# A change to a kernel

A Trainium2 kernel in raw Bass. Each change is traced through the code before it is run; then its result is given, and at the end why.

## The inputs

From the reference program:

~~~python
kernel_name = 'mk_adj_ffn_d1_adj_256_64fb1c'
~~~

The reference program's inputs, by name, type and shape:

~~~text
x: float32 [8, 2048, 256]
adj: int32 [8, 2048, 2048]
L0_gnn_W: float32 [512, 256]
L0_gnn_b: float32 [256]
L0_ffn_W_fx: float32 [512, 256]
L0_ffn_b_fx: float32 [512]
L0_ffn_W_x: float32 [512, 256]
L0_ffn_b_x: float32 [512]
L0_ffn_W_slice: float32 [64, 64]
L0_ffn_b_slice: float32 [64]
L0_ffn_temperature: float32 [1, 8, 1, 1]
L0_ffn_hy_in_w: float32 [1168, 512]
L0_ffn_hy_conv_w: float32 [640, 3]
L0_ffn_hy_conv_b: float32 [640]
L0_ffn_hy_dt_bias: float32 [8]
L0_ffn_hy_A_log: float32 [8]
L0_ffn_hy_D: float32 [8]
L0_ffn_hy_fcD_w: float32 [8, 512]
L0_ffn_hy_norm_w: float32 [512]
L0_ffn_hy_out_w: float32 [512, 512]
L0_ffn_out_w: float32 [256, 512]
L0_ffn_out_b: float32 [256]
~~~

## The kernel

This version passes the check below. Parts that the changes do not touch are left out, as marked.

~~~python
from contextlib import ExitStack
import concourse.bass as bass
from concourse import mybir
F32 = mybir.dt.float32
BF16 = mybir.dt.bfloat16
I32 = mybir.dt.int32
U32 = mybir.dt.uint32
ALU = mybir.AluOpType
ACT = mybir.ActivationFunctionType
AX_X = mybir.AxisListType.X
P = 128
B, N, C = 8, 2048, 256
H, HP, G = 8, 64, 64
DI = H * HP
NS = 64
CONV = DI + 2 * NS
K3 = 3
S = 25
TILES = N // P
PAIRS = TILES // 2
SEG = 8
NSEG = N // SEG
CAND = S + 1
TOP = 32
ROWS = N + 1
LN_EPS = 1e-5
BIG = 3.0e38
TOTAL = B * TILES
LAG = TILES + 4
def adj_ffn(nc, x, adj, gnn_w, gnn_b, wfx_t, b_fx, w_x, b_x, wslice_t, b_slice, temperature,
            in_w_t, conv_w, conv_b, dt_bias, a_log, d_skip, fcd_t, norm_w, hyout_t, out_w_t, out_b, out):
    x_rows = x.rearrange("b n c -> (b n) c")
    out_rows = out.rearrange("b n c -> (b n) c")
    adj_rows = adj.rearrange("b n m -> (b n) m")
    tables = [nc.dram_tensor(f"normed_table{j}", (ROWS, C), F32, kind="Internal").ap() for j in range(2)]
    x2_rows = nc.dram_tensor("x2_rows", (B * N, C), F32, kind="Internal").ap()
    turned = nc.dram_tensor("turned_weights", (B * N, DI), F32, kind="Internal").ap()
    with ExitStack() as ctx:
        def sb(name, shape, dt=F32):
            return ctx.enter_context(nc.sbuf_tensor("sb_" + name, shape, dt))
        def sem(name):
            return ctx.enter_context(nc.semaphore(name))
        bank = [ctx.enter_context(nc.psum_tensor(f"bank{i}", [P, 512], F32)) for i in range(8)]
# ... lines 44 to 76 left out
        w_out = sb("w_out", [P, 4, C])
# ... lines 78 to 144 left out
        ot_pair = sb("ot_pair", [P, 4, P])
        mix = sb("mix", [P, 4, C])
# ... lines 147 to 194 left out
        norm_used = sem("norm_used")
# ... lines 196 to 199 left out
        swcur_free = sem("swcur_free")
        final_psum = sem("final_psum")
        out_ready = sem("out_ready")
# ... lines 203 to 210 left out
        z_used = sem("z_used")
        scanned = sem("scanned")
        xs_copied = sem("xs_copied")
        mix2_psum = sem("mix2_psum")
        mix_half = sem("mix_half")
        sums_opened = sem("sums_opened")
        v3_ready = sem("v3_ready")
# ... lines 218 to 224 left out
        spread_copied = sem("spread_copied")
# ... lines 226 to 235 left out
        mix_psum = sem("mix_psum")
        mix_ready = sem("mix_ready")
        N_WEIGHTS = 20
        N_SLICE_LOADS = 7
        block = ctx.enter_context(nc.Block())
        def exists(m):
            return not isinstance(m, int) or 0 <= m < TOTAL
        def pairs(eng, b, start, pair, *flags):
            with eng.Fori(start, PAIRS - 2) as i:
                pair(b, i, 1, *flags)
            pair(b, PAIRS - 2, 2, *flags)
            pair(b, PAIRS - 1, 0, *flags)
        def over_batches(eng, pair):
            pair(0, 0, 1, False, False)
            pairs(eng, 0, 1, pair, False, False)
            for i in range(2):
                pair(1, i, 1, False, True)
            pairs(eng, 1, 2, pair, True, False)
            with eng.Fori(2, B - 1) as b:
                for i in range(2):
                    pair(b, i, 1, True, True)
                pairs(eng, b, 2, pair, True, False)
            for i in range(2):
                pair(B - 1, i, 0, True, True)
            with eng.Fori(2, PAIRS - 3) as i:
                pair(B - 1, i, 0, True, False)
            for i in range(PAIRS - 3, PAIRS):
                pair(B - 1, i, 0, True, False)
        def over_batches_by_table(eng, pair):
            pair(0, 0, 1, False, 0)
            pairs(eng, 0, 1, pair, False, 0)
            with eng.Fori(0, 2) as i:
                pair(1, i, 1, False, 1)
            pairs(eng, 1, 2, pair, True, 1)
            with eng.Fori(0, (B - 4) // 2) as j:
                for own in range(2):
                    pairs(eng, 2 * j + 2 + own, 0, pair, True, own)
            pairs(eng, B - 2, 0, pair, True, 0)
            with eng.Fori(0, PAIRS - 3) as i:
                pair(B - 1, i, 0, True, 1)
            for i in range(PAIRS - 3, PAIRS):
                pair(B - 1, i, 0, True, 1)
        def to_normalise(p, s, prepare):
            if prepare == 2:
                return [(slot, p + PAIRS + s) for slot in range(2)]
            return [(s, p + PAIRS)] if prepare else []
        @block.sync
        def _(sp):
# ... lines 284 to 329 left out
            ):
                sp.dma_start(dst, src).then_inc(weights_landed, 16)
            for m in range(1, 6):
                sp.wait_ge(adj_used, m)
                sp.dma_start(adj_t[:, :], adj_rows[m * P:(m + 1) * P, :]).then_inc(adj_landed, 16)
            def load_to_finish(m, s, loads):
                sp.wait_ge(swcur_free, m + 1)
                sp.wait_ge(swt_stored[s], 16 * loads + 16)
                sp.dma_start(sw_cur[:, s, :], turned[bass.ds(m * P, P), :]).then_inc(swcur_landed[s], 16)
                sp.wait_ge(out_ready, m + 1)
                sp.wait_ge(x2_stored[s], 16 * loads + 16)
                sp.dma_start(x2_back[:, s, :], x2_rows[bass.ds(m * P, P), :]).then_inc(x2_landed[s], 16)
            def store_finished(m, s):
                sp.wait_ge(out_ready, m + 3)
                sp.dma_start(out_rows[bass.ds(m * P, P), :], out_t[:, s, :]).then_inc(out_stored[s], 16)
            def pair(b, i, prepare, finish, own):
                p = b * PAIRS + i
                for s in range(2):
                    n = 2 * p + s
                    sp.wait_ge(xn_free, n + 1)
                    sp.wait_ge(table_stored[s], 16 * (p + 2))
                    sp.dma_start(xn_t[:, s, :], tables[own][bass.ds((2 * i + s) * P, P), :]).then_inc(xn_landed[s], 16)
                    if exists(n + 1):
                        sp.wait_ge(x_free, n + 1)
                        sp.dma_start(x_t[:, 1 - s, :], x_rows[bass.ds((n + 1) * P, P), :]
                                     ).then_inc(x_landed[1 - s], 16)
                    for slot, q in to_normalise(p, s, prepare):
                        sp.wait_ge(normed_ready, 2 * q + slot - 1)
                        sp.dma_start(ln_x[:, slot, :], x_rows[bass.ds((2 * q + slot) * P, P), :]
                                     ).then_inc(lnx_landed[slot], 16)
                    if finish:
                        load_to_finish(n - LAG, s, p - LAG // 2 + 1)
                    for slot, q in to_normalise(p, s, prepare):
                        row = (2 * i + s if prepare == 1 else 2 * (i + s) + slot) * P
                        sp.wait_ge(normed_ready, 2 * q + slot + 1)
                        sp.dma_start(tables[1 - own][bass.ds(row, P), :], ln_out[:, slot, :]
                                     ).then_inc(table_stored[slot], 16)
                    sp.wait_ge(x2_ready, n + 1)
                    sp.dma_start(x2_rows[bass.ds(n * P, P), :], x2[:, s, :]).then_inc(x2_stored[s], 16)
                    if finish:
                        store_finished(n - LAG, s)
                    if exists(n + 6):
                        sp.wait_ge(adj_used, n + 6)
                        sp.dma_start(adj_t[:, :], adj_rows[bass.ds((n + 6) * P, P), :]).then_inc(adj_landed, 16)
# ... lines 374 to 386 left out
            for s in range(2):
                sp.wait_ge(out_stored[s], 16 * (TOTAL // 2 + 1))
                sp.wait_ge(table_stored[s], 16 * (TOTAL // 2 + 1))
                sp.wait_ge(swt_stored[s], 16 * (TOTAL // 2 + 1))
                sp.wait_ge(x2_stored[s], 16 * (TOTAL // 2 + 1))
            sp.wait_ge(zero_rows_stored, 32)
        @block.gpsimd
        def _(pool):
            steps = [0]
            def stepped(ins):
                steps[0] += 1
                ins.then_inc(const_step, 1)
            def wait_steps():
                pool.wait_ge(const_step, steps[0])
            stepped(pool.memset(ident[:, :], 0.0))
            stepped(pool.memset(shift[:, :, :], 0.0))
# ... lines 403 to 418 left out
            def diagonal(view, base, pattern, fill=1.0):
                stepped(pool.affine_select(out=view, in_=view, compare_op=ALU.not_equal, fill=fill, base=base,
                                           pattern=pattern, channel_multiplier=1))
# ... lines 422 to 438 left out
            def pair(b, i, prepare, finish, own):
                p = b * PAIRS + i
                for s in range(2):
                    n = 2 * p + s
                    pool.wait_ge(table_stored[0], 16 * (PAIRS * (b + 1) + 1))
                    pool.wait_ge(table_stored[1], 16 * (PAIRS * (b + 1) + 1))
                    pool.wait_ge(gather_free, n + 1)
                    pool.wait_ge(indices_ready, n + 1)
                    pool.sem_inc(gathers_begun, 1)
                    for k in range(S):
                        pool.indirect_dma_start(
                            out=gathered[:, s, k * C:(k + 1) * C], out_offset=None, in_=tables[own],
                            in_offset=bass.IndirectOffsetOnAxis(ap=indices[:, s, k:k + 1], axis=0),
                        ).then_inc(rows_gathered[s], 16)
            over_batches_by_table(pool, pair)
        @block.vector
        def _(v):
            def ln1_stats(s, loads):
                v.wait_ge(lnx_landed[s], 16 * loads)
                v.bn_stats(stats1[:, s, :], ln_x[:, s, :])
                v.drain()
                v.bn_aggr(mv1[:, s, :], stats1[:, s, :]).then_inc(ln1_var_ready, 1)
            def make_keys(m):
                v.wait_ge(bits_psum, m + 1)
                v.scalar_tensor_tensor(out=keys[:, :], in0=bank[7][:, C:2 * C], scalar=0.0, in1=seg_base[:, :],
                                       op0=ALU.is_gt, op1=ALU.mult)
                v.drain()
                v.tensor_tensor(keys[:, :], keys[:, :], bank[7][:, C:2 * C], ALU.add).then_inc(keys_ready, 1)
            def top32(*jobs):
                for r in range(TOP // 8):
                    v.drain()
                    for best, values in jobs:
                        v.max(best[:, 8 * r:8 * r + 8], values)
                    if r < TOP // 8 - 1:
                        v.drain()
                        for best, values in jobs:
                            v.match_replace(values, best[:, 8 * r:8 * r + 8], values, 0.0)
# ... lines 476 to 492 left out
            def table_indices(s):
                v.tensor_scalar(indices[:, s, 0:S], first[:, 0:S], -1.0, float(N), ALU.mult, ALU.add
                                ).then_inc(indices_ready, 1)
            def maximum_floor(s):
                v.tensor_scalar(floor[:, s:s + 1], first[:, S:S + 1], 0.0, -BIG, ALU.is_gt, ALU.mult)
# ... lines 498 to 551 left out
            v.sem_inc(setup_done, 1)
            def finish_tile(m, s, q):
                v.wait_ge(x2_landed[s], 16 * (q + 1))
                v.wait_ge(out_stored[s], 16 * (q + 1))
                v.wait_ge(final_psum, m + 1)
                v.tensor_tensor(out_t[:, s, :], x2_back[:, s, :], bank[7][:, 0:C], ALU.add).then_inc(out_ready, 1)
            def head_maxima(m):
                v.wait_ge(logits_psum, m + 1)
                v.tensor_reduce(head_max[:, :], bank[5][:, :].rearrange("p (h g) -> p h g", h=H), AX_X, ALU.max)
                v.drain()
                v.tensor_scalar(head_neg[:, :], head_max[:, :], -1.0, None, ALU.mult).then_inc(max_ready, 1)
            def slice_weights(m):
                v.wait_ge(exp_ready, m + 1)
                v.reciprocal(head_rec[:, :], head_sum[:, :])
                v.drain()
                v.tensor_tensor(sw[:, :].rearrange("p (h g) -> p h g", h=H),
                                expo[:, :].rearrange("p (h g) -> p h g", h=H),
                                head_rec[:, :].unsqueeze(2).to_broadcast([P, H, G]), ALU.mult
                                ).then_inc(sw_ready, 1)
            def add_norm(m):
                v.wait_ge(norm_psum, m + 1)
                v.tensor_tensor(norm_sum[:, :], norm_sum[:, :], bank[6][:, 508:512], ALU.add).then_inc(norm_used, 1)
            def pair(b, i, prepare, finish, mixing):
                p = b * PAIRS + i
                for s in range(2):
                    n = 2 * p + s
                    v.wait_ge(rows_gathered[s], 16 * S * (p + 1))
                    if exists(n + 2):
                        table_indices(s)
                    v.tensor_reduce(agg[:, :], gathered[:, s, :].rearrange("p (k c) -> p c k", k=S), AX_X, ALU.max
                                    ).then_inc(gather_free, 1)
                    v.drain()
                    v.tensor_scalar(agg_f[:, :], agg[:, :], floor[:, s:s + 1], None, ALU.max).then_inc(agg_ready, 1)
                    if mixing:
                        mix_steps(b, i, s, 0)
                    if exists(n - 1):
                        head_maxima(n - 1)
                    for slot, q in to_normalise(p, s, prepare):
                        ln1_stats(slot, q + 1)
                    if exists(n + 4):
                        make_keys(n + 4)
                    if exists(n + 2):
                        maximum_floor(s)
                    if exists(n + 4):
                        top32(by_segment, by_column)
                    elif exists(n + 3):
                        top32(by_column)
                    if mixing:
                        mix_steps(b, i, s, 1)
                    if exists(n - 1):
                        slice_weights(n - 1)
                    v.wait_ge(x_landed[s], 16 * (p + 1))
                    v.wait_ge(x2_stored[s], 16 * (p + 1))
                    v.wait_ge(gnn_psum, n + 1)
                    v.scalar_tensor_tensor(out=x2[:, s, :], in0=bank[4][:, 0:C], scalar=0.0, in1=x_t[:, s, :],
                                           op0=ALU.max, op1=ALU.add).then_inc(x2_ready, 1)
                    v.drain()
                    v.bn_stats(stats2[:, :], x2[:, s, :]).then_inc(x_free, 1)
                    v.drain()
                    v.bn_aggr(mv2[:, :], stats2[:, :]).then_inc(ln2_var_ready, 1)
                    if exists(n + 4):
                        unpack_segments()
                    if finish and exists(n - LAG):
                        finish_tile(n - LAG, s, p - LAG // 2)
                    if exists(n - 1):
                        add_norm(n - 1)
                    if mixing:
                        mix_steps(b, i, s, 2)
            def copy_sums(done):
                v.drain()
                v.tensor_copy(snorm[:, :], norm_sum[:, :])
                v.drain()
                v.memset(norm_sum[:, :], 0.0)
                v.wait_ge(sums_psum, done)
                v.tensor_copy(tok_sum[:, 1, :], bank[1][:, :]).then_inc(sums_copied, 1)
            def slice_tokens(done):
                by_head = "p (h c) -> p h c"
                v.wait_ge(slices_psum, done)
                v.tensor_scalar(den[:, :], bank[6][0:G, 0:H], 1e-5, None, ALU.add)
                v.tensor_tensor(u[:, :].rearrange(by_head, h=H), bfx[:, :].rearrange(by_head, h=H),
                                bank[6][0:G, 0:H].unsqueeze(2).to_broadcast([G, H, HP]), ALU.mult)
                v.drain()
                v.reciprocal(rden[:, :], den[:, :])
                v.tensor_tensor(u[:, :], u[:, :], bank[2][0:G, :], ALU.add)
                v.drain()
                v.tensor_tensor(u[:, :].rearrange(by_head, h=H), u[:, :].rearrange(by_head, h=H),
                                rden[:, :].unsqueeze(2).to_broadcast([G, H, HP]), ALU.mult).then_inc(u_ready, 1)
            def conv_taps(done):
                v.wait_ge(v_psum, done)
                taps = conv_bc[:, :].rearrange("p (c k) -> p k c", k=K3)
                for k in range(K3):
                    v.tensor_tensor(v3[:, k, 0:DI], bank[2][0:G, :], taps[:, k, 0:DI], ALU.mult)
                    last = v.tensor_tensor(v3[:, k, DI:CONV], bank[6][0:G, 0:2 * NS], taps[:, k, DI:CONV], ALU.mult)
                last.then_inc(v3_ready, 1)
            def decays(done):
                v.wait_ge(softplus_parts, done)
                v.scalar_tensor_tensor(out=dt_v[:, :], in0=dt_y[:, :], scalar=0.0, in1=dt_l[:, :],
# ... lines 649 to 657 left out
                v.tensor_tensor(z_r, z_r, bank[2][0:G, :], ALU.mult).then_inc(z_used, 1)
            def conv_silu(done):
                v.wait_ge(conv_exp, done)
                v.tensor_scalar(xbc[:, :], xbc[:, :], 1.0, None, ALU.add)
                v.drain()
                v.reciprocal(xbc[:, :], xbc[:, :])
                v.drain()
                v.tensor_tensor(xbc[:, 0:DI], xbc[:, 0:DI], bank[2][:, :], ALU.mult)
                v.tensor_tensor(xbc[:, DI:CONV], xbc[:, DI:CONV], bank[6][:, 0:2 * NS], ALU.mult
                                ).then_inc(xbc_ready, 1)
            def scan_decays(done):
                v.wait_ge(spread_psum, done)
                v.tensor_tensor_scan(prod, bank[2][:, :], delta[:, :, :].rearrange("p h t -> p (h t)"),
                                     0.0, ALU.mult, ALU.add).then_inc(scanned, 1)
            def mixing_weights(done):
                prod3 = prod.rearrange("p (h t) -> p h t", h=H)
                dt_col = bank[6][:, 256:256 + H]
# ... lines 675 to 685 left out
            def gate(done):
# ... lines 687 to 694 left out
                v.drain()
                v.tensor_tensor_reduce(out=ysq, in0=yg, in1=yg, scale=1.0, scalar=0.0,
                                       op0=ALU.mult, op1=ALU.add, accum_out=ss[:, :]).then_inc(ss_ready, 1)
                v.wait_ge(rs_ready, done)
                v.tensor_scalar(yg, yg, rs[:, 1:2], None, ALU.mult).then_inc(yg_ready, 1)
            def pair_outputs(done):
                v.wait_ge(ot_psum, done)
                ot = bank[2][:, 0:4 * G].rearrange("p (m g) -> p m g", m=4)
                v.tensor_copy(ot_pair[0:G, :, 0:G], ot[0:G])
                v.tensor_copy(ot_pair[G:P, :, G:P], ot[G:P]).then_inc(ot_ready, 1)
            def keep_mix(done):
                v.wait_ge(mix2_psum, done)
                v.tensor_copy(mix[:, 2:4, :], bank[2][:, :].rearrange("p (m c) -> p m c", m=2)
                              ).then_inc(mix_ready, 1)
            steps = {(0, 2): (copy_sums,), (1, 0): (slice_tokens,), (1, 1): (conv_taps,), (1, 2): (decays,),
                     (2, 0): (conv_silu,), (2, 1): (scan_decays,), (2, 2): (mixing_weights,), (3, 0): (gate,),
                     (3, 1): (pair_outputs,), (3, 2): (keep_mix,)}
            def mix_steps(b, i, s, point):
                for step in steps.get((2 * i + s, point), ()):
                    step(b)
            over_batches(v, pair)
            head_maxima(TOTAL - 1)
            slice_weights(TOTAL - 1)
            add_norm(TOTAL - 1)
            for m in range(TOTAL - LAG, TOTAL - TILES):
                finish_tile(m, m % 2, m // 2)
            for at in sorted(steps):
                for step in steps[at]:
                    step(B)
            with v.Fori((TOTAL - TILES) // 2, TOTAL // 2) as q:
                for s in range(2):
                    finish_tile(2 * q + s, s, q)
        @block.scalar
        def _(act):
            def normalise(dst, src, mv, part, ready):
                nc.scalar.activation(part[:, 0:1], mv[:, 1:2], ACT.Ln, bias=eps_col[:, 0:1])
                nc.scalar.activation(part[:, 2:3], mv[:, 0:1], ACT.Copy, scale=-1.0)
                act.drain()
                nc.scalar.activation(part[:, 1:2], part[:, 0:1], ACT.Exp, scale=-0.5)
                act.drain()
                nc.scalar.activation(part[:, 3:4], part[:, 2:3], ACT.Identity, scale=part[:, 1:2])
                act.drain()
                nc.scalar.activation(dst, src, ACT.Identity, scale=part[:, 1:2], bias=part[:, 3:4]
                                     ).then_inc(ready, 1)
            def normalise1(m, s, q):
                act.wait_ge(table_stored[s], 16 * (q + 1))
                act.wait_ge(ln1_var_ready, m + 1)
                normalise(ln_out[:, s, :], ln_x[:, s, :], mv1[:, s, :], rstd1, normed_ready)
            def make_mask(m):
                act.wait_ge(adj_landed, 16 * (m + 1))
                if not isinstance(m, int) or m > 0:
                    act.wait_ge(bits_psum, m)
                nc.scalar.activation(mask[:, :], adj_t[:, :], ACT.Sign).then_inc(adj_used, 1)
                act.drain()
                nc.scalar.activation(mask[:, :], mask[:, :], ACT.Square).then_inc(masked, 1)
            def exponentials(m):
                act.wait_ge(max_ready, m + 1)
                for h in range(H):
                    cols = slice(h * G, (h + 1) * G)
                    last = nc.scalar.activation(expo[:, cols], bank[5][:, cols], ACT.Exp, bias=head_neg[:, h:h + 1],
                                                accum_out=head_sum[:, h:h + 1])
                last.then_inc(exp_ready, 1)
            def keep_turned(m, s, q):
                act.wait_ge(swt_stored[s], 16 * (q + 1))
                act.wait_ge(swt_psum, m + 1)
                nc.scalar.activation(swt_out[:, s, :], bank[3][:, :], ACT.Copy).then_inc(swt_kept, 1)
                act.wait_ge(swt_kept, m + 3)
                act.dma_start(turned[bass.ds(m * P, P), :], swt_out[:, s, :]).then_inc(swt_stored[s], 16)
# ... lines 763 to 772 left out
            def pair(b, i, prepare, finish, mixing):
                p = b * PAIRS + i
                for s in range(2):
                    n = 2 * p + s
                    if mixing:
                        mix_steps(b, i, s, 0)
                    if exists(n - 1):
                        exponentials(n - 1)
                    for slot, q in to_normalise(p, s, prepare):
                        normalise1(2 * q + slot, slot, q)
                    act.wait_ge(h_psum, n + 1)
                    nc.scalar.activation(h_t[:, :, :], bank[3][:, :].rearrange("p (m c) -> p m c", m=4), ACT.Copy
                                         ).then_inc(h_ready, 1)
                    if exists(n + 5):
                        make_mask(n + 5)
                    if mixing:
                        mix_steps(b, i, s, 1)
                    if exists(n - 1):
                        keep_turned(n - 1, 1 - s, p - 1 + s)
                    act.wait_ge(ln2_var_ready, n + 1)
                    normalise(xn2[:, s, :], x2[:, s, :], mv2, rstd2, xn2_ready)
                    act.wait_ge(xn2t_psum, n + 1)
                    nc.scalar.activation(xn2_t[:, :, :], bank[4][:, C:2 * C].rearrange("p (m c) -> p m c", m=2),
                                         ACT.Copy).then_inc(xn2t_ready, 1)
                    if mixing:
                        mix_steps(b, i, s, 2)
            def copy_sums(done):
                act.wait_ge(sums_psum, done)
                nc.scalar.activation(tok_sum[:, 0, :], bank[0][:, :], ACT.Copy).then_inc(sums_copied, 1)
            def copy_u(done):
                act.wait_ge(ut_psum, done)
                nc.scalar.activation(u_t[:, :, :], bank[6][:, 0:4 * G].rearrange("p (m g) -> p m g", m=4), ACT.Copy
                                     ).then_inc(ut_ready, 1)
            def softplus(done):
# ... lines 807 to 815 left out
                act.drain()
                nc.scalar.activation(dt_l[:, :], dt_a[:, :], ACT.Ln, bias=ones_col[0:G, 0:1]
                                     ).then_inc(softplus_parts, 1)
                act.wait_ge(log_decay_ready, done)
                nc.scalar.activation(decay[:, :], log_decay[:, :], ACT.Exp).then_inc(decay_ready, 1)
            def conv_exps(done):
                act.wait_ge(conv_psum, done)
                nc.scalar.activation(xbc[:, 0:DI], bank[2][:, :], ACT.Exp, scale=-1.0)
                nc.scalar.activation(xbc[:, DI:CONV], bank[6][:, 0:2 * NS], ACT.Exp, scale=-1.0
                                     ).then_inc(conv_exp, 1)
            def copy_bc(done):
                act.wait_ge(spread_psum, done)
                nc.scalar.activation(bc_t, bank[6][0:G, 0:2 * P], ACT.Copy).then_inc(spread_copied, 1)
            def copy_xs(done):
                act.wait_ge(gram_psum, done)
                nc.scalar.activation(xs_t[:, :, :], bank[2][:, 0:4 * G].rearrange("p (m g) -> p m g", m=4), ACT.Copy
                                     ).then_inc(xs_copied, 1)
            def root_mean_square(done):
                act.wait_ge(ss_ready, done)
                nc.scalar.activation(rs[:, 0:1], ss[:, :], ACT.Ln, scale=1.0 / DI, bias=eps_col[0:G, 0:1])
                act.drain()
                nc.scalar.activation(rs[:, 1:2], rs[:, 0:1], ACT.Exp, scale=-0.5).then_inc(rs_ready, 1)
            def copy_yg(done):
                act.wait_ge(ygt_psum, done)
                nc.scalar.activation(yg_t[:, :, :], bank[6][:, 0:4 * G].rearrange("p (m g) -> p m g", m=4), ACT.Copy
                                     ).then_inc(ygt_ready, 1)
            def keep_mix(done):
                act.wait_ge(mix_psum, done)
                nc.scalar.activation(mix[:, 0:2, :], bank[2][:, :].rearrange("p (m c) -> p m c", m=2), ACT.Copy
                                     ).then_inc(mix_half, 1)
            steps = {(0, 2): (copy_sums,), (1, 1): (copy_u,), (1, 2): (softplus,), (2, 0): (conv_exps,),
                     (2, 1): (copy_bc,), (2, 2): (copy_xs,), (3, 0): (root_mean_square,), (3, 1): (copy_yg,),
                     (3, 2): (keep_mix,)}
            def mix_steps(b, i, s, point):
                for step in steps.get((2 * i + s, point), ()):
                    step(b)
            over_batches(act, pair)
            exponentials(TOTAL - 1)
            keep_turned(TOTAL - 1, 1, TOTAL // 2 - 1)
            for at in sorted(steps):
                for step in steps[at]:
                    step(B)
        @block.tensor
        def _(pe):
            mm = nc.tensor.matmul
            def open_sums():
                for k in range(2):
                    mm(bank[k][:, :], zeros[0:1, 0:P], zeros[0:1, 0:1].to_broadcast([1, DI]), start=True, stop=False,
                       skip_group_check=True)
            def turn(bank_cols, source, size=P):
                return mm(bank_cols, source, ident[0:size, 0:size], start=True, stop=True)
            def finish_tile(m, s, loads, mixes):
                pe.wait_ge(mix_ready, mixes)
                pe.wait_ge(swcur_landed[s], 16 * loads)
                for k in range(4):
                    last = mm(bank[7][:, 0:C], sw_cur[:, s, k * P:(k + 1) * P], mix[:, k, :],
                              start=(k == 0), stop=False)
                last.then_inc(swcur_free, 1)
                mm(bank[7][:, 0:C], ones[:, :], bout[:, :], start=False, stop=True).then_inc(final_psum, 1)
            def pack_bits(m):
                pe.wait_ge(masked, m + 1)
                if not isinstance(m, int) or m > 0:
                    pe.wait_ge(keys_ready, m)
                columns = mask[:, :].rearrange("p (g e) -> p e g", e=SEG)
                for e in range(SEG):
                    last = mm(bank[7][:, C:2 * C], pack[:, e, :], columns[:, e, :], start=(e == 0), stop=(e == SEG - 1))
                last.then_inc(bits_psum, 1)
            def add_slices(m, s):
                pe.wait_ge(sw_ready, m + 1)
                for k in range(4):
                    last = nc.tensor.transpose(bank[3][:, k * P:(k + 1) * P], sw[:, k * P:(k + 1) * P], ident[:, :])
                last.then_inc(swt_psum, 1)
                pe.wait_ge(norm_used, m + 1)
                for k in range(4):
                    last = mm(bank[6][:, 508 + k:509 + k], sw[:, k * P:(k + 1) * P], ones_col[:, :],
                              start=True, stop=True)
                last.then_inc(norm_psum, 1)
                for k in range(2):
                    mm(bank[k][:, :], xn2[:, s, k * P:(k + 1) * P], sw[:, :], start=False, stop=False,
                       skip_group_check=True)
# ... lines 896 to 915 left out
            def pair(b, i, prepare, finish, mixing):
                p = b * PAIRS + i
                for s in range(2):
                    n = 2 * p + s
                    pe.wait_ge(swt_kept, n + 1)
                    pe.wait_ge(xn_landed[s], 16 * (p + 1))
                    for k in range(2):
                        last = nc.tensor.transpose(bank[3][:, k * P:(k + 1) * P], xn_t[:, s, k * P:(k + 1) * P],
                                                   ident[:, :])
                    last.then_inc(xn_free, 1)
                    if mixing:
                        mix_steps(b, i, s, 0)
                    pe.wait_ge(agg_ready, n + 1)
                    for k in range(2):
                        last = nc.tensor.transpose(bank[3][:, (2 + k) * P:(3 + k) * P], agg_f[:, k * P:(k + 1) * P],
                                                   ident[:, :])
                    last.then_inc(h_psum, 1)
                    pe.wait_ge(h_ready, n + 1)
                    for k in range(4):
                        mm(bank[4][:, 0:C], h_t[:, k, :], wg[:, k, :], start=(k == 0), stop=False)
                    mm(bank[4][:, 0:C], ones[:, :], wg_b[:, :], start=False, stop=True).then_inc(gnn_psum, 1)
                    if finish:
                        pe.wait_ge(out_ready, n - LAG + 2)
                    if exists(n + 5):
                        pack_bits(n + 5)
                    else:
                        pe.wait_ge(keys_ready, TOTAL)
                    if finish:
                        finish_tile(n - LAG, s, p - LAG // 2 + 1, b - 1 if mixing else b)
                    if mixing:
                        mix_steps(b, i, s, 1)
                    if exists(n - 1):
                        add_slices(n - 1, 1 - s)
                    pe.wait_ge(xn2_ready, n + 1)
                    for k in range(2):
                        last = nc.tensor.transpose(bank[4][:, C + k * P:C + (k + 1) * P],
                                                   xn2[:, s, k * P:(k + 1) * P], ident[:, :])
                    last.then_inc(xn2t_psum, 1)
                    pe.wait_ge(xn2t_ready, n + 1)
                    for k in range(2):
                        mm(bank[5][:, :], xn2_t[:, k, :], wlog[:, k, :], start=(k == 0), stop=False)
                    mm(bank[5][:, :], ones[:, :], blog[:, :], start=False, stop=True).then_inc(logits_psum, 1)
                    if mixing:
                        pe.wait_ge(norm_used, n + 1)
                        mix_steps(b, i, s, 2)
            def close_sums(done):
                for k in range(2):
                    last = mm(bank[k][:, :], zeros[0:1, 0:P], zeros[0:1, 0:1].to_broadcast([1, DI]), start=False,
                              stop=True, skip_group_check=True)
                last.then_inc(sums_psum, 1)
                pe.wait_ge(sums_copied, 2 * done)
                open_sums()
            def slice_tokens(done):
                for h in range(H):
                    cols = slice(h * HP, (h + 1) * HP)
                    for k in range(2):
                        mm(bank[2][0:G, cols], tok_sum[:, k, cols], wfx[:, k, cols], start=(k == 0), stop=(k == 1))
                for j in range(2):
                    last = mm(bank[6][0:G, 0:H].rearrange("p (m j) -> p j m", j=2)[:, j, :],
                              ident[:, j * G:(j + 1) * G], snorm[:, :], start=True, stop=True)
                last.then_inc(slices_psum, 1)
            def project_in(done):
                pe.wait_ge(u_ready, done)
                for k in range(4):
                    last = turn(bank[6][:, k * G:(k + 1) * G], u[:, k * P:(k + 1) * P], G)
                last.then_inc(ut_psum, 1)
                pe.wait_ge(ut_ready, done)
                for dst, c0, c1 in ((bank[2][0:G, :], DI, 2 * DI), (bank[6][0:G, 0:2 * NS], 2 * DI, DI + CONV)):
                    for k in range(4):
                        last = mm(dst, u_t[:, k, :], w_in[:, k, c0:c1], start=(k == 0), stop=(k == 3))
                last.then_inc(v_psum, 1)
            def project_gate(done):
                pe.wait_ge(v3_ready, done)
                for k in range(4):
                    mm(bank[6][0:G, P:P + G], w_dt[:, k, :], u_t[:, k, :], start=(k == 0), stop=(k == 3))
                for k in range(4):
                    last = mm(bank[2][0:G, :], u_t[:, k, :], w_in[:, k, 0:DI], start=(k == 0), stop=(k == 3))
                last.then_inc(zdt_psum, 1)
            def convolve(done):
                pe.wait_ge(z_used, done)
                for dst, c0, c1 in ((bank[2][:, :], 0, DI), (bank[6][:, 0:2 * NS], DI, CONV)):
                    for k in range(K3):
                        mm(dst, shift[:, k, :], v3[:, k, c0:c1], start=(k == 0), stop=False)
                    last = mm(dst, ones[:, :], convb[:, c0:c1], start=False, stop=True)
                last.then_inc(conv_psum, 1)
            def spread(done):
                pe.wait_ge(decay_ready, done)
                pe.wait_ge(xbc_ready, done)
                for h in range(H):
                    mm(bank[2][:, h * G:(h + 1) * G], head_sel[:, h, :], decay[:, :], start=True, stop=True)
                mm(bank[6][:, 256:256 + H], dt_blocks[:, :], head_of_row[:, :], start=True, stop=True)
                for j in range(2):
                    last = turn(bank[6][0:G, j * P:(j + 1) * P], xbc[:, DI + j * NS:DI + (j + 1) * NS])
                last.then_inc(spread_psum, 1)
                pe.wait_ge(spread_copied, done)
            def correlate(done):
                pe.wait_ge(scanned, done)
                for k in range(4):
                    turn(bank[2][:, k * G:(k + 1) * G], xbc[0:G, k * P:(k + 1) * P], G)
                mm(bank[6][:, 264:264 + P], bc_t[:, 0:P], bc_t[:, P:2 * P], start=True, stop=True
                   ).then_inc(gram_psum, 1)
            def outputs(done):
                pe.wait_ge(xs_copied, done)
                pe.wait_ge(wmix_ready, done)
                for k in range(4):
                    mm(bank[6][0:G, 400:400 + H], xs_t[:, k, :], fcd[:, k, :], start=(k == 0), stop=False)
                mm(bank[6][0:G, 400:400 + H], ones[0:1, 0:G], dskip[:, :], start=False, stop=True)
                for h in range(H):
                    last = mm(bank[2][0:G, h * HP:(h + 1) * HP], w_mix[:, h, :], xbc[:, h * HP:(h + 1) * HP],
                              start=True, stop=True)
                last.then_inc(y_psum, 1)
            def project_out(done):
                pe.wait_ge(yg_ready, done)
                for k in range(4):
                    last = turn(bank[6][:, k * G:(k + 1) * G], yg[:, k * P:(k + 1) * P], G)
                last.then_inc(ygt_psum, 1)
                pe.wait_ge(ygt_ready, done)
                for m in range(4):
                    for k in range(4):
                        last = mm(bank[2][:, m * G:(m + 1) * G], w_hyout[:, k, m * P:(m + 1) * P], yg_t[:, k, :],
                                  start=(k == 0), stop=(k == 3))
                last.then_inc(ot_psum, 1)
            def make_mix(done):
                pe.wait_ge(ot_ready, done)
                for half in range(2):
                    if half == 1:
                        pe.wait_ge(mix_half, done)
                    for m in range(2 * half, 2 * half + 2):
                        last = mm(bank[2][:, (m % 2) * C:(m % 2 + 1) * C], ot_pair[:, m, :], w_out[:, m, :],
                                  start=True, stop=True)
                    last.then_inc((mix_psum, mix2_psum)[half], 1)
            steps = {(0, 2): (close_sums,), (1, 0): (slice_tokens,), (1, 1): (project_in,), (1, 2): (project_gate,),
                     (2, 0): (convolve,), (2, 1): (spread,), (2, 2): (correlate,), (3, 0): (outputs,),
                     (3, 1): (project_out,), (3, 2): (make_mix,)}
            def mix_steps(b, i, s, point):
                for step in steps.get((2 * i + s, point), ()):
                    step(b)
            over_batches(pe, pair)
            add_slices(TOTAL - 1, 1)
            for m in range(TOTAL - LAG, TOTAL - TILES):
                pe.wait_ge(out_ready, m + 2)
                finish_tile(m, m % 2, m // 2 + 1, B - 1)
            for at in sorted(steps):
                for step in steps[at]:
                    step(B)
            with pe.Fori((TOTAL - TILES) // 2, TOTAL // 2) as q:
                for s in range(2):
                    pe.wait_ge(out_ready, 2 * q + s + 2)
                    finish_tile(2 * q + s, s, q + 1, B)
def kernel(x, adj, L0_gnn_W, L0_gnn_b, L0_ffn_W_fx, L0_ffn_b_fx, L0_ffn_W_x, L0_ffn_b_x, L0_ffn_W_slice,
           L0_ffn_b_slice, L0_ffn_temperature, L0_ffn_hy_in_w, L0_ffn_hy_conv_w, L0_ffn_hy_conv_b,
# ... lines 1067 to 1085 left out
    for name, array in arrays.items():
        inputs[f"in_{name}"] = np.ascontiguousarray(array)
        args[name] = nc.dram_tensor(f"in_{name}", array.shape, mybir.dt.from_np(array.dtype),
                                    kind="ExternalInput").ap()
    args["out"] = nc.dram_tensor("out_x", (B, N, C), F32, kind="ExternalOutput").ap()
# ... lines 1091 to 1094 left out
~~~

## The check

Each version is built for the chip and then run in the instruction-level simulator with its race detector on. The run must end, and the outputs must be finite and agree with the reference within bounds. A version can fail by a data race, a semaphore race, a deadlock, NaN or inf, wrong values, a read of memory that it has not written, or a refusal by the build. The simulator fills memory that was never written with NaN and refuses most reads of bytes that still belong to an earlier tile.

## Change 1, to the kernel above

~~~diff
--- before.py
+++ after.py
@@ -26,7 +26,8 @@
 LN_EPS = 1e-5
 BIG = 3.0e38
 TOTAL = B * TILES
-LAG = TILES + 4
+MIX_PAIRS = 5
+LAG = TILES + 2 * MIX_PAIRS
 def adj_ffn(nc, x, adj, gnn_w, gnn_b, wfx_t, b_fx, w_x, b_x, wslice_t, b_slice, temperature,
             in_w_t, conv_w, conv_b, dt_bias, a_log, d_skip, fcd_t, norm_w, hyout_t, out_w_t, out_b, out):
     x_rows = x.rearrange("b n c -> (b n) c")
@@ -211,7 +212,7 @@
         z_used = sem("z_used")
         scanned = sem("scanned")
         xs_copied = sem("xs_copied")
-        mix2_psum = sem("mix2_psum")
+        mix3_psum = sem("mix3_psum")
         mix_half = sem("mix_half")
         sums_opened = sem("sums_opened")
         v3_ready = sem("v3_ready")
@@ -241,32 +242,31 @@
         def exists(m):
             return not isinstance(m, int) or 0 <= m < TOTAL
         def pairs(eng, b, start, pair, *flags):
-            with eng.Fori(start, PAIRS - 2) as i:
-                pair(b, i, 1, *flags)
+            if start < PAIRS - 3:
+                with eng.Fori(start, PAIRS - 2) as i:
+                    pair(b, i, 1, *flags)
+            else:
+                pair(b, start, 1, *flags)
             pair(b, PAIRS - 2, 2, *flags)
             pair(b, PAIRS - 1, 0, *flags)
         def over_batches(eng, pair):
             pair(0, 0, 1, False, False)
             pairs(eng, 0, 1, pair, False, False)
-            for i in range(2):
+            for i in range(MIX_PAIRS):
                 pair(1, i, 1, False, True)
-            pairs(eng, 1, 2, pair, True, False)
+            pairs(eng, 1, MIX_PAIRS, pair, True, False)
             with eng.Fori(2, B - 1) as b:
-                for i in range(2):
+                for i in range(MIX_PAIRS):
                     pair(b, i, 1, True, True)
-                pairs(eng, b, 2, pair, True, False)
-            for i in range(2):
-                pair(B - 1, i, 0, True, True)
-            with eng.Fori(2, PAIRS - 3) as i:
-                pair(B - 1, i, 0, True, False)
-            for i in range(PAIRS - 3, PAIRS):
-                pair(B - 1, i, 0, True, False)
+                pairs(eng, b, MIX_PAIRS, pair, True, False)
+            for i in range(PAIRS):
+                pair(B - 1, i, 0, True, i < MIX_PAIRS)
         def over_batches_by_table(eng, pair):
             pair(0, 0, 1, False, 0)
             pairs(eng, 0, 1, pair, False, 0)
-            with eng.Fori(0, 2) as i:
+            with eng.Fori(0, MIX_PAIRS) as i:
                 pair(1, i, 1, False, 1)
-            pairs(eng, 1, 2, pair, True, 1)
+            pairs(eng, 1, MIX_PAIRS, pair, True, 1)
             with eng.Fori(0, (B - 4) // 2) as j:
                 for own in range(2):
                     pairs(eng, 2 * j + 2 + own, 0, pair, True, own)
@@ -695,6 +695,7 @@
                 v.drain()
                 v.tensor_tensor_reduce(out=ysq, in0=yg, in1=yg, scale=1.0, scalar=0.0,
                                        op0=ALU.mult, op1=ALU.add, accum_out=ss[:, :]).then_inc(ss_ready, 1)
+            def divide_by_root(done):
                 v.wait_ge(rs_ready, done)
                 v.tensor_scalar(yg, yg, rs[:, 1:2], None, ALU.mult).then_inc(yg_ready, 1)
             def pair_outputs(done):
@@ -703,12 +704,13 @@
                 v.tensor_copy(ot_pair[0:G, :, 0:G], ot[0:G])
                 v.tensor_copy(ot_pair[G:P, :, G:P], ot[G:P]).then_inc(ot_ready, 1)
             def keep_mix(done):
-                v.wait_ge(mix2_psum, done)
-                v.tensor_copy(mix[:, 2:4, :], bank[2][:, :].rearrange("p (m c) -> p m c", m=2)
-                              ).then_inc(mix_ready, 1)
-            steps = {(0, 2): (copy_sums,), (1, 0): (slice_tokens,), (1, 1): (conv_taps,), (1, 2): (decays,),
-                     (2, 0): (conv_silu,), (2, 1): (scan_decays,), (2, 2): (mixing_weights,), (3, 0): (gate,),
-                     (3, 1): (pair_outputs,), (3, 2): (keep_mix,)}
+                v.wait_ge(mix_psum, done)
+                v.tensor_copy(mix[:, 2, :], bank[6][:, 0:C])
+                v.wait_ge(mix3_psum, done)
+                v.tensor_copy(mix[:, 3, :], bank[2][:, 0:C]).then_inc(mix_ready, 1)
+            steps = {(1, 0): (copy_sums,), (1, 2): (slice_tokens,), (2, 2): (conv_taps,), (4, 0): (decays,),
+                     (5, 0): (conv_silu,), (5, 2): (scan_decays,), (6, 1): (mixing_weights,), (7, 0): (gate,),
+                     (7, 1): (divide_by_root,), (8, 1): (pair_outputs,), (9, 2): (keep_mix,)}
             def mix_steps(b, i, s, point):
                 for step in steps.get((2 * i + s, point), ()):
                     step(b)
@@ -716,11 +718,12 @@
             head_maxima(TOTAL - 1)
             slice_weights(TOTAL - 1)
             add_norm(TOTAL - 1)
-            for m in range(TOTAL - LAG, TOTAL - TILES):
-                finish_tile(m, m % 2, m // 2)
-            for at in sorted(steps):
-                for step in steps[at]:
-                    step(B)
+            for i in range(MIX_PAIRS):
+                for s in range(2):
+                    mix_steps(B, i, s, 0)
+                    mix_steps(B, i, s, 1)
+                    finish_tile(TOTAL - LAG + 2 * i + s, s, (TOTAL - LAG) // 2 + i)
+                    mix_steps(B, i, s, 2)
             with v.Fori((TOTAL - TILES) // 2, TOTAL // 2) as q:
                 for s in range(2):
                     finish_tile(2 * q + s, s, q)
@@ -794,7 +797,8 @@
                     act.wait_ge(xn2t_psum, n + 1)
                     nc.scalar.activation(xn2_t[:, :, :], bank[4][:, C:2 * C].rearrange("p (m c) -> p m c", m=2),
                                          ACT.Copy).then_inc(xn2t_ready, 1)
-                    if mixing:
+                    if mixing and (2 * i + s, 2) in steps:
+                        act.wait_ge(norm_used, n + 1)
                         mix_steps(b, i, s, 2)
             def copy_sums(done):
                 act.wait_ge(sums_psum, done)
@@ -816,6 +820,7 @@
                 act.drain()
                 nc.scalar.activation(dt_l[:, :], dt_a[:, :], ACT.Ln, bias=ones_col[0:G, 0:1]
                                      ).then_inc(softplus_parts, 1)
+            def exp_decays(done):
                 act.wait_ge(log_decay_ready, done)
                 nc.scalar.activation(decay[:, :], log_decay[:, :], ACT.Exp).then_inc(decay_ready, 1)
             def conv_exps(done):
@@ -843,16 +848,19 @@
                 act.wait_ge(mix_psum, done)
                 nc.scalar.activation(mix[:, 0:2, :], bank[2][:, :].rearrange("p (m c) -> p m c", m=2), ACT.Copy
                                      ).then_inc(mix_half, 1)
-            steps = {(0, 2): (copy_sums,), (1, 1): (copy_u,), (1, 2): (softplus,), (2, 0): (conv_exps,),
-                     (2, 1): (copy_bc,), (2, 2): (copy_xs,), (3, 0): (root_mean_square,), (3, 1): (copy_yg,),
-                     (3, 2): (keep_mix,)}
+            steps = {(1, 0): (copy_sums,), (2, 0): (copy_u,), (3, 2): (softplus,), (4, 2): (exp_decays, conv_exps),
+                     (5, 2): (copy_bc,), (6, 1): (copy_xs,), (7, 0): (root_mean_square,), (7, 2): (copy_yg,),
+                     (9, 2): (keep_mix,)}
             def mix_steps(b, i, s, point):
                 for step in steps.get((2 * i + s, point), ()):
                     step(b)
             over_batches(act, pair)
             exponentials(TOTAL - 1)
             keep_turned(TOTAL - 1, 1, TOTAL // 2 - 1)
+            act.wait_ge(norm_used, TOTAL + 1)
             for at in sorted(steps):
+                if keep_mix in steps[at]:
+                    act.wait_ge(swcur_free, TOTAL - TILES + 2)
                 for step in steps[at]:
                     step(B)
         @block.tensor
@@ -923,7 +931,8 @@
                         last = nc.tensor.transpose(bank[3][:, k * P:(k + 1) * P], xn_t[:, s, k * P:(k + 1) * P],
                                                    ident[:, :])
                     last.then_inc(xn_free, 1)
-                    if mixing:
+                    if mixing and (2 * i + s, 0) in steps:
+                        pe.wait_ge(norm_used, n)
                         mix_steps(b, i, s, 0)
                     pe.wait_ge(agg_ready, n + 1)
                     for k in range(2):
@@ -955,7 +964,7 @@
                     for k in range(2):
                         mm(bank[5][:, :], xn2_t[:, k, :], wlog[:, k, :], start=(k == 0), stop=False)
                     mm(bank[5][:, :], ones[:, :], blog[:, :], start=False, stop=True).then_inc(logits_psum, 1)
-                    if mixing:
+                    if mixing and (2 * i + s, 2) in steps:
                         pe.wait_ge(norm_used, n + 1)
                         mix_steps(b, i, s, 2)
             def close_sums(done):
@@ -963,9 +972,9 @@
                     last = mm(bank[k][:, :], zeros[0:1, 0:P], zeros[0:1, 0:1].to_broadcast([1, DI]), start=False,
                               stop=True, skip_group_check=True)
                 last.then_inc(sums_psum, 1)
+            def slice_tokens(done):
                 pe.wait_ge(sums_copied, 2 * done)
                 open_sums()
-            def slice_tokens(done):
                 for h in range(H):
                     cols = slice(h * HP, (h + 1) * HP)
                     for k in range(2):
@@ -974,11 +983,12 @@
                     last = mm(bank[6][0:G, 0:H].rearrange("p (m j) -> p j m", j=2)[:, j, :],
                               ident[:, j * G:(j + 1) * G], snorm[:, :], start=True, stop=True)
                 last.then_inc(slices_psum, 1)
-            def project_in(done):
+            def turn_tokens(done):
                 pe.wait_ge(u_ready, done)
                 for k in range(4):
                     last = turn(bank[6][:, k * G:(k + 1) * G], u[:, k * P:(k + 1) * P], G)
                 last.then_inc(ut_psum, 1)
+            def project_xbc(done):
                 pe.wait_ge(ut_ready, done)
                 for dst, c0, c1 in ((bank[2][0:G, :], DI, 2 * DI), (bank[6][0:G, 0:2 * NS], 2 * DI, DI + CONV)):
                     for k in range(4):
@@ -1007,9 +1017,9 @@
                 for j in range(2):
                     last = turn(bank[6][0:G, j * P:(j + 1) * P], xbc[:, DI + j * NS:DI + (j + 1) * NS])
                 last.then_inc(spread_psum, 1)
-                pe.wait_ge(spread_copied, done)
             def correlate(done):
                 pe.wait_ge(scanned, done)
+                pe.wait_ge(spread_copied, done)
                 for k in range(4):
                     turn(bank[2][:, k * G:(k + 1) * G], xbc[0:G, k * P:(k + 1) * P], G)
                 mm(bank[6][:, 264:264 + P], bc_t[:, 0:P], bc_t[:, P:2 * P], start=True, stop=True
@@ -1024,11 +1034,12 @@
                     last = mm(bank[2][0:G, h * HP:(h + 1) * HP], w_mix[:, h, :], xbc[:, h * HP:(h + 1) * HP],
                               start=True, stop=True)
                 last.then_inc(y_psum, 1)
-            def project_out(done):
+            def turn_outputs(done):
                 pe.wait_ge(yg_ready, done)
                 for k in range(4):
                     last = turn(bank[6][:, k * G:(k + 1) * G], yg[:, k * P:(k + 1) * P], G)
                 last.then_inc(ygt_psum, 1)
+            def project_out(done):
                 pe.wait_ge(ygt_ready, done)
                 for m in range(4):
                     for k in range(4):
@@ -1037,27 +1048,30 @@
                 last.then_inc(ot_psum, 1)
             def make_mix(done):
                 pe.wait_ge(ot_ready, done)
-                for half in range(2):
-                    if half == 1:
-                        pe.wait_ge(mix_half, done)
-                    for m in range(2 * half, 2 * half + 2):
-                        last = mm(bank[2][:, (m % 2) * C:(m % 2 + 1) * C], ot_pair[:, m, :], w_out[:, m, :],
-                                  start=True, stop=True)
-                    last.then_inc((mix_psum, mix2_psum)[half], 1)
-            steps = {(0, 2): (close_sums,), (1, 0): (slice_tokens,), (1, 1): (project_in,), (1, 2): (project_gate,),
-                     (2, 0): (convolve,), (2, 1): (spread,), (2, 2): (correlate,), (3, 0): (outputs,),
-                     (3, 1): (project_out,), (3, 2): (make_mix,)}
+                for m in range(3):
+                    dst = bank[2][:, m * C:(m + 1) * C] if m < 2 else bank[6][:, 0:C]
+                    last = mm(dst, ot_pair[:, m, :], w_out[:, m, :], start=True, stop=True)
+                last.then_inc(mix_psum, 1)
+            def end_mix(done):
+                pe.wait_ge(mix_half, done)
+                mm(bank[2][:, 0:C], ot_pair[:, 3, :], w_out[:, 3, :], start=True, stop=True).then_inc(mix3_psum, 1)
+            steps = {(0, 2): (close_sums,), (1, 1): (slice_tokens,), (2, 0): (turn_tokens,), (2, 1): (project_xbc,),
+                     (3, 0): (project_gate,), (4, 1): (convolve,), (5, 1): (spread,), (6, 0): (correlate,),
+                     (6, 2): (outputs,), (7, 1): (turn_outputs,), (8, 0): (project_out,), (9, 0): (make_mix,),
+                     (9, 2): (end_mix,)}
             def mix_steps(b, i, s, point):
                 for step in steps.get((2 * i + s, point), ()):
                     step(b)
             over_batches(pe, pair)
             add_slices(TOTAL - 1, 1)
-            for m in range(TOTAL - LAG, TOTAL - TILES):
-                pe.wait_ge(out_ready, m + 2)
-                finish_tile(m, m % 2, m // 2 + 1, B - 1)
-            for at in sorted(steps):
-                for step in steps[at]:
-                    step(B)
+            pe.wait_ge(norm_used, TOTAL + 1)
+            for i in range(MIX_PAIRS):
+                for s in range(2):
+                    mix_steps(B, i, s, 0)
+                    mix_steps(B, i, s, 1)
+                    pe.wait_ge(out_ready, TOTAL - LAG + 2 * i + s + 2)
+                    finish_tile(TOTAL - LAG + 2 * i + s, s, (TOTAL - LAG) // 2 + i + 1, B - 1)
+                    mix_steps(B, i, s, 2)
             with pe.Fori((TOTAL - TILES) // 2, TOTAL // 2) as q:
                 for s in range(2):
                     pe.wait_ge(out_ready, 2 * q + s + 2)
~~~

### Trace

1. The diff, in order.
 - `LAG` goes from 20 to 26, with `MIX_PAIRS = 5`.
 - Semaphore `mix2_psum` becomes `mix3_psum`.
 - `pairs` avoids a one-trip Fori, and both iterators give mixing five pairs. In `over_batches` the last batch is unrolled.
 - Vector: `divide_by_root` is split off, `keep_mix` reads banks 6 and 2, and both the step table and the tail are new.
 - Scalar: `exp_decays` is split off, a `norm_used` wait precedes point 2, and the tail waits on `norm_used` and `swcur_free`.
 - Tensor: `norm_used` waits precede points 0 and 2. `open_sums` and the `spread_copied` wait move. `turn_tokens`, `turn_outputs` and `end_mix` are split off. The third mix block goes to bank 6, and the tail interleaves.

2. Iteration. `pairs(..., 5, ...)` gives pair 5 with prepare 1, pair 6 with prepare 2, and pair 7 with 0. Start 0 or 1 keeps the Fori. Batch 1 turns `finish` on at pair 5: n=26, n-LAG=0, p=13, so q=13-13=0 and loads=1. At the end n=127 finishes tile 101. The tails take 102..111, then 112..127. Both iterators agree. The SP tail is among the left-out lines and is not judged.

3. Is the right `mix` used? Tiles 16b..16b+9 finish 16b-26..16b-17, which is batch b-2, with `mixes` b-1. Tile 16b+10 finishes 16b-16 with `mixes` b. These match. In the tail 102..111 are batch 6 and use B-1=7.

4. May `mix` be overwritten while TensorE reads it? `make_mix` at (9,0) raises `mix_psum` before `finish_tile` of tile 9. Scalar's `keep_mix` at (9,2) comes after `act.wait_ge(xn2t_psum, n + 1)`, whose transposes are issued after that finish. The Trainium skill (TensorE page) states that matmuls complete in program order. Vector's copy follows its own `finish_tile`, which waits on `final_psum`. In the tail, Scalar waits `swcur_free` >= 114. Its loads use m+1 with two slots, so the start value is 2, and tile 111 brings 2+112=114. Vector's tail finishes 111 first. This is ordered.

5. Sums. Tile 16b-1 is added in tile 16b before (0,2) `close_sums`. `open_sums` now stands in (1,1), before `add_slices(16b)` of tile 1, and after `sums_copied` reaches 2*done from both (1,0) copies. Vector's `copy_sums` at (1,0) lies after `add_norm(16b-1)` and before `add_norm(16b)`. The norm split is also right.

6. Bank 6 is shared with columns 508:512. `add_norm(m)` leaves `norm_used` at m+2 (start 1, from the wait m+1 for m=0). TensorE's point 0 wait of n means `add_norm(n-2)`, the newest reader; point 2's n+1 means `add_norm(n-1)`. Point 1 has no new wait. Can `slice_tokens` at (1,1) meet `add_norm(n-2)`? TensorE has passed `agg_ready` n+1, raised on Vector after tile n-1's `add_norm`. That closes it.

7. Bank 6, step by step, against `add_slices(n-1)`, which follows point 1.
 - (1,1) is read by Vector at (1,2), after `add_norm`. The next TensorE write is `turn_tokens`, which waits `u_ready`.
 - (2,0) is read by Scalar `copy_u`. (2,1) waits `ut_ready` before tile 2's norm write.
 - (2,1) is read by `conv_taps` at (2,2). (3,0) waits `v3_ready`.
 - (3,0) is read by `softplus` at (3,2), after `norm_used` n+1. Tile 4's norm write follows `convolve`, which waits `z_used`, behind `softplus_parts`.
 - (4,1) is read by `conv_exps` at (4,2) after `norm_used`, then by `conv_silu` at (5,0). `spread` waits `xbc_ready`.
 - (5,1) is read by `copy_bc` at (5,2). `correlate` waits `spread_copied` and `scanned`.

8. `correlate` is at (6,0), but Vector's `mixing_weights`, reading bank 6, is at (6,1). Can TensorE's `add_slices(n-1)` write bank 6 meanwhile? It first waits `sw_ready`, raised by Vector's `slice_weights(n-1)`, which is issued after point 1. Vector's queue is strict FIFO, so the reads are over. `outputs` at (6,2) then waits `xs_copied`, `wmix_ready` and `norm_used`. `gate` at (7,0) is likewise before tile 7's `sw_ready`.

9. `turn_outputs` at (7,1) waits `yg_ready`. `copy_yg` at (7,2) waits `norm_used` n+1, so neither the norm matmuls nor the Vector read overlaps it, and (8,0) waits `ygt_ready`. `make_mix` at (9,0) writes bank 6 0:256. Norm matmuls at 508:512 with start clear only bits, and the data stays, as the Trainium skill's PSUM page states. Vector reads at (9,2) after `add_norm`. TensorE's next bank 6 write is tile 10's `add_slices`, behind the `sw_ready` that follows `keep_mix`.

10. Bank 2. Scalar reads 0:512 at (9,2). `end_mix` waits `mix_half` before rewriting 0:256, and Vector waits `mix3_psum`. `mix_ready` therefore covers Scalar's half too. Indices: `m < 2` gives columns 0:256 and 256:512, m=2 goes to bank 6 and m=3 back to bank 2. These are legal within one bank.

11. Deadlock in the main body?
 - TensorE (2,1) needs Scalar (2,0), which needs TensorE (2,0).
 - TensorE (4,1) needs Vector (4,0), then Scalar (3,2).
 - Scalar (4,2) needs `log_decay_ready` from (4,0) and `conv_psum`.
 - TensorE (7,1) needs Vector (7,1), then Scalar (7,0), then Vector (7,0), then TensorE (6,2).
 - TensorE (9,2) needs Scalar (9,2), which needs (9,0) and tile 9's `add_norm`; none waits on TensorE (9,2).

 No printed cycle. `decays` is partly left out; its result feeds `exp_decays`, whose `decay` feeds `spread`.

12. Tail. `norm_used` reaches 129 after `add_norm(127)`, equal to `TOTAL + 1`. TensorE waits `out_ready` 104 for tile 102; with a start of 2, finishing tile 101 gives 104. Position 0: finish 102, then `close_sums`. Position 1: Vector copies at (1,0), TensorE slices at (1,1), both finish 103. Position 6: `correlate`, `mixing_weights`, finish 108, `outputs`. Position 9: `make_mix`, finish 111, `swcur_free` 114, Scalar copy, `end_mix`, Vector copy. It runs through, and `mix_ready` 8 opens tiles 112 onward.

13. Are new same-engine hazards opened? `norm_sum` is cleared at (1,0), and `head_maxima` drains before the next `add_norm`. `divide_by_root` still waits on `rs_ready`, behind `ss_ready`. Aliases such as `yg` and `prod` are in left-out lines, but the order of the steps is kept.

14. Weighing: no fault is found. The riskiest new access is Vector's bank 6 read in `mixing_weights` at (6,1) beside TensorE's norm write, closed by `pe.wait_ge(sw_ready, m + 1)`. The `mix` overwrite at (9,2) is closed by `xn2t_psum` and `final_psum`. What remains is the unseen SP tail and the aliases. The forecast is a pass.

Verdict before the run: it passes the check (chance of passing: 84 in 100).

### Result

The version passed the check.

## Why change 1 passed

A near version failed with a data race:

~~~text
RaceCondition: Single-core race (core 0)
READ(sb_mix) without proper synchronization with prior op WRITE(sb_mix) which is Activation instruction #3209, but this READ is only synchronized with Activation instructions through #3208.
Prior Instruction I-12847 : ACT Activation wait:S[mix_psum]>=8 out=[dt.float32@sb_mix_set:[[1024, 128], [1, 512]]] in=[dt.float32@bank2_set:[[512, 128], [1, 512]], 0, 1, 0] func=ActivationFunctionType.Copy  update:S[mix_half]++1
[cut]
~~~

From that version to this one:

~~~diff
--- before.py
+++ after.py
@@ -860,4 +860,6 @@
             act.wait_ge(norm_used, TOTAL + 1)
             for at in sorted(steps):
+                if keep_mix in steps[at]:
+                    act.wait_ge(swcur_free, TOTAL - TILES + 2)
                 for step in steps[at]:
                     step(B)
~~~

The weak point is the last mix. Scalar's `keep_mix` writes `mix[:, 0:2, :]` after `mix_psum`, while tile 111 must still read the previous batch's `mix`. In the old kernel TensorE finished every tile below `TOTAL - TILES` before running any step for `B`, so `mix_psum` at 8 implied those reads were over. The new TensorE tail runs `make_mix` at (9, 0), then `finish_tile` of tile 111, then `end_mix`.

In the main body Scalar reaches (9, 2) only past `act.wait_ge(xn2t_psum, n + 1)`, whose transposes follow that tile's finish. The tail has no such wait. `act.wait_ge(swcur_free, TOTAL - TILES + 2)` replaces it: 114 is the implied start of 2 plus one increment for each of tiles 0 to 111, raised on the last matmul that reads `mix`.

The near version lacks exactly this wait and the `if` that guards it. Its message names the Activation write that waits `mix_psum` at 8 and updates `mix_half`, and a READ of `sb_mix` not ordered with it. The reader is not named; it is likely a `finish_tile` matmul of tile 111. Vector's half is held by its own `finish_tile`, through `final_psum`.

The deciding rule comes from the code and the message: a semaphore raised before a read cannot license overwriting what is read.

On a chip. No chip run of this version is shown, and a pass in the simulator leaves that open.

The trace in hindsight. The forecast was right. Step 4 decided it: it separated the body's `xn2t_psum` order from the tail's `swcur_free` order and counted 2+112=114, which matches `TOTAL - TILES + 2`. Step 12 placed that wait in the run of position 9. Step 14 ranks `mixing_weights` highest and, for `mix`, repeats only `xn2t_psum` and `final_psum`; the tail's line stands in steps 4 and 12. Steps 8, 11 and 13 touch partly left-out `mixing_weights`, `gate`, `decays` and aliases, and the starts of 2 are inferred from waits. The pass settles, for the simulator, the open doubts about the SP tail and the aliases.

To carry over. When an epilogue interleaves work that used to run one after the other, recheck each buffer overwrite there: an order that the main loop gets from an unrelated wait, here `xn2t_psum`, must hold again in the tail, as here by a wait on the last reader's semaphore.
